# A change to a kernel

A Trainium2 kernel in raw Bass. Each change is traced through the code before it is run; then its result is given, and at the end why.

## The inputs

From the reference program:

~~~python
kernel_name = 'mk_decoder_postln_d1_seqx_r4_9ef18f'
~~~

The reference program's inputs, by name, type and shape:

~~~text
x: float32 [16, 128, 256]
ctx_1024: float32 [16, 128, 256]
L0_attn_wq_lin: float32 [256, 256]
L0_attn_bq_lin: float32 [256]
L0_attn_wk_lin: float32 [256, 256]
L0_attn_bk_lin: float32 [256]
L0_attn_wv_lin: float32 [256, 256]
L0_attn_bv_lin: float32 [256]
L0_attn_wq_loc: float32 [256, 256]
L0_attn_bq_loc: float32 [256]
L0_attn_wk_loc: float32 [256, 256]
L0_attn_bk_loc: float32 [256]
L0_attn_wv_loc: float32 [256, 256]
L0_attn_bv_loc: float32 [256]
L0_attn_wo: float32 [256, 256]
L0_attn_bo: float32 [256]
L0_attn_wg1: float32 [768, 256]
L0_attn_bg1: float32 [256]
L0_attn_wg2: float32 [256, 256]
L0_attn_bg2: float32 [256]
L0_attn_rel_bias: float32 [129, 16]
L0_attn_ln_g: float32 [256]
L0_attn_ln_b: float32 [256]
L0_xattn_Wq: float32 [256, 256]
L0_xattn_Wk: float32 [256, 256]
L0_xattn_Wv: float32 [256, 256]
L0_xattn_Wo: float32 [256, 256]
L0_ffn_router_weight: float32 [32, 256]
L0_ffn_router_bias: float32 [32]
L0_ffn_gate_w: float32 [32, 128, 256]
L0_ffn_up_w: float32 [32, 128, 256]
L0_ffn_down_w: float32 [32, 256, 128]
L0_ffn_shared_gate_w: float32 [256, 256]
L0_ffn_shared_up_w: float32 [256, 256]
L0_ffn_shared_down_w: float32 [256, 256]
~~~

## The kernel

This version passes the check below. Parts that the changes do not touch are left out, as marked.

~~~python
from contextlib import ExitStack
import concourse.bass as bass
import numpy as np
from concourse import mybir
F32 = mybir.dt.float32
F16 = mybir.dt.float16
ALU = mybir.AluOpType
ACT = mybir.ActivationFunctionType
AX_X = mybir.AxisListType.X
U32 = mybir.dt.uint32
P = 128
D = 256
KT = D // P
NB = 16
NH = 16
HD = D // NH
HALF = 32
NG = 4
GH = NH // NG
# ... lines 20 to 24 left out
EI = 128
# ... lines 26 to 40 left out
C_WG1, C_WG2, C_WO = 1536, 2304, 2560
W1COLS = 2816
C_XQ, C_XK, C_XV, C_XO = 0, 256, 512, 768
# ... lines 44 to 54 stand in the diff
    return [2 * g, 2 * g + 1, NH // 2 + 2 * g, NH // 2 + 2 * g + 1]
def wait(eng, sem, value):
    if not isinstance(value, int) or value > 0:
        eng.wait_ge(sem, value)
# ... lines 59 to 66 left out
    def wait(self, pe, use, n):
        i = n + self.lags[use]
        for order in self.orders:
            k = order.index(use) if use in order else 0
            while use in order and i + k // len(order) >= 0:
                k -= 1
                prev = order[k % len(order)]
                tile = i + k // len(order) - self.lags[prev]
                if 0 <= tile < NB:
                    pe.wait_ge(self.emptied[prev], self.reads.get(prev, 1) * (tile + 1))
                    break
def at(n):
    return bass.ds(n, 1)
def decoder_kernel(nc, x, ctx_t, wcat, vecs, rowvecs, rel_bias, consts, masks, experts, rbias_d, out):
    es = ExitStack()
    with es:
# ... lines 83 to 85 left out
        def sem(name):
            stage_sems.append(nc.alloc_semaphore(name=name))
            return stage_sems[-1]
        banks = [es.enter_context(nc.psum_tensor(f"bank{i}", [P, 512], F32)) for i in range(8)]
        xs = sb("xs", [P, NB, D])
        hT = sb("hT", [P, NB, 2, KT, P], F16)
        w2_hi = sb("w2_hi", [P, KT, W2COLS], F16)
        w2_lo = sb("w2_lo", [P, KT, W2COLS], F16)
        ident = sb("ident", [P, P])
        par = sb("par", [P, 2])
        vec = sb("vec", [P, NVEC])
# ... lines 97 to 103 stand in the diff
        w_lo_done, w_lo_late = sem("w_lo_done"), sem("w_lo_late")
        parq_ready, bo_ready = sem("parq_ready"), sem("bo_ready")
        setup = sem("setup")
        halfbg_ready = sem("halfbg_ready")
        pad_set, padded = sem("pad_set"), sem("padded")
        x_rows = nc.dram_tensor("x_rows", ((NE * BLOCKS + 1) * P, RW), U32, kind="Internal").ap()
        y_rows = nc.dram_tensor("y_rows", (NDEST, D), F32, kind="Internal").ap()
        x_tiles = x.rearrange("b p d -> p b d")
        w_tiles = wcat.rearrange("(k p) c -> p k c", p=P)
        lasting = len(stage_sems)
        with ExitStack() as st:
            def s1(name, shape, dt=F32):
                return sb(name, shape, dt, st)
            w_hi = s1("w_hi", [P, KT, W1COLS], F16)
            w_lo = s1("w_lo", [P, KT, W1COLS], F16)
            w_parts = ((w_hi, w2_hi), (w_lo, w2_lo))
            wst = s1("wst", [P, WB, KT, WCHUNK])
            rel = s1("rel", [P, NG, GH, P])
            rows = s1("rows", [P, 5 * D])
# ... lines 123 to 135 left out
            share, bo2 = s1("share", [P, P], F16), s1("bo2", [P, 2 * D], F16)
# ... lines 137 to 168 left out
            def wait_split(eng, c):
                if c >= NPROJ:
                    eng.wait_ge(w_lo_late, c - NPROJ + 1)
                else:
                    wait(eng, w_lo_done, c + 1)
            def pieces_at(i, table):
                return table.get(i, ())
            o_bank, shared_banks = banks[4], banks[0:4] + banks[5:8]
            LAGS = {"PJ3": 3, "P0": 4, "PJ4": 2, "P1": 4, "KV0": 4, "KV1": 4, "PJ1": 3, "TT": 5, "WO": 7, "S0": 3, "S1": 3, "S2": 3,
                    "S3": 3, "Z2": 6, "P2": 4, "PJ2": 2, "PJ5": 2, "T": 0, "P3": 4, "Z1": 5, "NUM": 4}
            ORDERS = [["PJ4", "S3"],
                      ["KV0", "WO", "Z2", "Z1"],
                      ["S2", "NUM"],
                      ["PJ1", "PJ2", "P3"],
                      ["P0", "S0", "PJ5"],
                      ["P1", "S1", "T"],
                      ["PJ3", "KV1", "TT", "P2"]]
# ... lines 186 to 189 left out
            wait_turn = Turns(ORDERS, LAGS, {"Z1": 2, "Z2": 2, "PJ1": 2, "PJ3": 2, "PJ4": 2, "PJ5": 2}, emptied).wait
            k_bank = room["PJ5"][:, 0:KT * P].rearrange("p (k t) -> p k t", k=KT)
# ... lines 192 to 207 left out
            mixa, mixb, mixhi_r, mixlo_r = sem("mixa"), sem("mixb"), sem("mixhi_r"), sem("mixlo_r")
            ln2_stat, ln2_mv, ln2_var, ln2_rstd = sem("ln2_stat"), sem("ln2_mv"), sem("ln2_var"), sem("ln2_rstd")
            x1_ready = sem("x1_ready")
# ... lines 211 to 232 stand in the diff
                    pool.memset(padrow[:, D:D + 1], PAD_DEST).then_inc(pad_set, 1)
                    pool.memset(padrow[:].bitcast(F32)[:, D + 1:D + 2], 0.0).then_inc(pad_set, 1)
                    pool.memset(neghalf[:], -0.5).then_inc(setup, 1)
                    pool.memset(share[:], 2.0 / P).then_inc(setup, 1)
                    pool.memset(vlin[:, :, D:D + 1], 1.0).then_inc(setup, 1)
# ... lines 238 to 245 stand in the diff
                        cs = slice(col, col + width)
                        pool.tensor_tensor(w_parts[1][t][:, :, cs], wst[:, c % WB, :, 0:width], w_parts[0][t][:, :, cs], ALU.subtract
                                           ).then_inc(w_lo_late, 1)
# ... lines 249 to 256 left out
                    def hTlo(n):
                        if live(n):
                            pool.wait_ge(hThi_ready, n + 1)
                            pool.tensor_tensor(hT[:, n, 1], hTf[:, n % 2], hT[:, n, 0], ALU.subtract).then_inc(hTlo_ready, 1)
# ... lines 261 to 268 left out
                    def ma(n):
                        if live(n):
# ... lines 271 to 273 left out
                            pool.tensor_tensor(gt[:, s], gt[:, s], ldif[:, s], ALU.mult).then_inc(mixa, 1)
# ... lines 275 to 288 left out
                    def ld(n):
                        if live(n):
# ... lines 291 to 293 left out
                            pool.tensor_tensor(ldif[:, s], lwTf[:, s, 0:2], lwTf[:, s, 2:4], ALU.subtract).then_inc(ldif_r, 1)
                    def lwlo(n):
                        if live(n):
# ... lines 297 to 299 left out
                            pool.tensor_tensor(lwT_lo[:, s], lwTf[:, s], lwT_hi[:, s], ALU.subtract).then_inc(lwlo_r, 1)
                    def mlo(n):
                        if live(n):
# ... lines 303 to 306 left out
                            pool.tensor_tensor(mix_lo[:, s], mix[:, s], mix_hi[:, s], ALU.subtract).then_inc(mixlo_r, 1)
                    def kqn(n):
                        if live(n):
                            s = n % 2
                            pool.wait_ge(emptied["PJ1"], 2 * n + 1)
                            pool.wait_ge(emptied["PJ3"], 2 * (n + 1))
                            wait(pool, kq_ex, n - 1)
                            pool.tensor_scalar(kq_neg[:, s], kq[:, s], 0.0, None, ALU.min).then_inc(kq_min, 1)
                    def z1lo(n):
                        if live(n):
# ... lines 317 to 319 left out
                            pool.tensor_tensor(z1_lo[:, s], z1f[:, s], z1_hi[:, s], ALU.subtract).then_inc(z1lo_r, 1)
                    def vlo(n):
                        if live(n):
# ... lines 323 to 325 left out
                            pool.tensor_tensor(vloc_lo[:, s, :, 0:HD], vloc[:, s].rearrange("p (h d) -> p h d", h=NH), vloc_hi[:, s, :, 0:HD],
                                               ALU.subtract).then_inc(vlo_r, 1)
                    def xn_(n):
                        if live(n):
# ... lines 330 to 332 left out
                            pool.tensor_scalar(xn[:, s], xs[:, n], mv[:, s, 0:1], rstd[:, s], ALU.subtract, ALU.mult).then_inc(xn_ready, 1)
                    def x1(n):
                        if live(n):
                            s = n % 2
                            pool.wait_ge(ln2_rstd, n + 1)
                            pool.tensor_scalar(xs[:, n], yt[:, s], mv2[:, s, 0:1], rstd2[:, s], ALU.subtract, ALU.mult).then_inc(x1_ready, 1)
# ... lines 339 to 345 left out
                    for i in range(NB + 8):
# ... lines 347 to 361 left out
                        for c in pieces_at(i, POOL_PIECES):
                            low_part(c)
                @block.scalar
                def _(act):
                    def high_part(c):
# ... lines 367 to 376 stand in the diff
                            wait(act, hTlo_ready, n - 1)
                            for k in range(KT):
# ... lines 379 to 386 left out
                    def vhi(n):
                        if live(n):
                            s = n % 2
                            act.wait_ge(emptied["PJ2"], n + 1)
# ... lines 391 to 398 left out
                    def qhi(n):
                        if live(n):
                            act.wait_ge(filled["PJ4"], n + 1)
                            wait(act, sc_ps[NG - 1], n - 1)
                            for k in range(KT):
                                act.activation(q_hi[:, n % 2, k], room["PJ4"][:, k * P:(k + 1) * P], ACT.Identity,
                                               bias=vec[:, V_BQLOC + k:V_BQLOC + k + 1]).then_inc(qhi_r, 1)
                    def kfh(n):
                        if live(n):
                            act.wait_ge(filled["PJ5"], n + 1)
                            wait(act, parq_ready, 1 - n)
# ... lines 410 to 418 left out
                    def exps(n, g):
                        if live(n):
                            act.wait_ge(sc_part[g], (GH - 1) * (n + 1))
                            act.wait_ge(sc_rd[g], n + 1)
                            for j in range(GH):
                                done = act.activation(sc[:, g, j], sc[:, g, j], ACT.Exp, bias=mn[:, n % 2, g, j:j + 1], scale=-1.0)
                            done.then_inc(sc_exp[g], 1)
# ... lines 426 to 452 left out
                            wait(act, filled["Z2"], n - 1)
                            act.activation(z1_hi[:, n % 2], z1f[:, n % 2], ACT.Copy).then_inc(z1hi_r, 1)
# ... lines 455 to 460 stand in the diff
                                act.activation(gt[:, n % 2, k], room["Z2"][:, k * P:(k + 1) * P], ACT.Tanh,
                                               bias=halfbg2[:, k:k + 1], scale=0.5).then_inc(emptied["Z2"], 1)
                    for i in range(NB + 6):
# ... lines 464 to 483 left out
                        for c in pieces_at(i, ACT_PIECES):
                            high_part(c)
                @block.vector
                def _(dve):
                    def low_part(c):
                        t, col, width = W_PIECES[c]
                        dve.wait_ge(w_hi_done, c + 1)
# ... lines 491 to 515 stand in the diff
                            wait(dve, xn_ready, n - 1)
                            dve.bn_aggr(mv[:, s], stats[:, s]).then_inc(ln_mv, 1)
# ... lines 518 to 533 stand in the diff
                        if live(n):
                            dve.wait_ge(filled["PJ3"], n + 1)
                            wait(dve, filled["NUM"], n - 1)
                            for k in range(KT):
                                dve.tensor_scalar(kq[:, n % 2, D + k * P:D + (k + 1) * P], room["PJ3"][:, k * P:(k + 1) * P],
                                                  vec[:, V_BQLIN + k:V_BQLIN + k + 1], None, ALU.add).then_inc(emptied["PJ3"], 1)
# ... lines 540 to 544 left out
                    def qlo(n):
                        if live(n):
# ... lines 547 to 549 left out
                            for k in range(KT):
                                dve.scalar_tensor_tensor(q_lo[:, s, k], room["PJ4"][:, k * P:(k + 1) * P], vec[:, V_BQLOC + k:V_BQLOC + k + 1],
                                                         q_hi[:, s, k], ALU.add, ALU.subtract).then_inc(emptied["PJ4"], 1)
                    def kfl(n):
                        if live(n):
# ... lines 555 to 557 left out
                            for b in range(2):
                                dve.scalar_tensor_tensor(k_lo[:, s, :, b], k_bank, parq[:, b:b + 1], k_hi[:, s, :, b], ALU.mult, ALU.subtract
                                                         ).then_inc(emptied["PJ5"], 1)
# ... lines 561 to 566 stand in the diff
                                dve.tensor_tensor_reduce(
                                    out=sc[:, g, j], in0=sc_bank[g][:, j * P:(j + 1) * P], in1=rel[:, g, j],
                                    scale=-1.0, scalar=-NEG, op0=ALU.add, op1=ALU.min, accum_out=mn[:, n % 2, g, j:j + 1]
                                ).then_inc(sc_rd[g] if j == GH - 1 else sc_part[g], 1)
                    def p_low(n, g):
                        if live(n):
                            dve.wait_ge(pThi_r[g], n + 1)
                            wait(dve, pv_ps, NG * n + g - 1)
                            dve.tensor_tensor(pT_lo[:, g % 2], pT_bank[g][:].rearrange("p (h k) -> p h k", h=GH), pT_hi[:, g % 2],
                                              ALU.subtract).then_inc(pT_rd[g], 1)
# ... lines 577 to 581 left out
                    def lw1(n):
                        if live(n):
# ... lines 584 to 586 left out
                            dve.tensor_tensor(lw[:, s, 1].rearrange("p (h d) -> p h d", h=NH), o_heads[:, :, 0:HD],
                                              rsum[:, s].unsqueeze(2).to_broadcast([P, NH, HD]), ALU.mult).then_inc(pv_rd, 1)
                    def lw0(n):
                        if live(n):
# ... lines 591 to 599 left out
                            dve.tensor_scalar(lw[:, s, 0], room["NUM"][:, 0:D], rden[:, s], None, ALU.mult).then_inc(emptied["NUM"], 1)
                    def yt_(n):
                        if live(n):
# ... lines 603 to 605 left out
                            dve.scalar_tensor_tensor(yt[:, s], xs[:, n], 4.0, room["WO"][:, 0:D], ALU.mult, ALU.add).then_inc(emptied["WO"], 1)
# ... lines 607 to 615 left out
                    for i in range(NB + 8):
# ... lines 617 to 631 left out
                        lw0(i - 5)
                        rs(i - 5)
                        p_low(i - 4, 0)
# ... lines 635 to 646 stand in the diff
                            pe.wait_ge(emptied["PJ4"], 2 * (n + 1))
                            pe.wait_ge(emptied["PJ5"], 2 * (n + 1))
                            for j in range(NG):
                                wait_turn(pe, f"S{j}", n)
                            for m in range(KT):
                                for t, (qq, kk) in enumerate(((q_hi, k_hi), (q_hi, k_lo), (q_lo, k_hi))):
                                    for j in range(NG):
                                        r = slice(32 * j, 32 * j + 32)
                                        done = pe.matmul(sc_bank[j][:, m * 2 * P:(m + 1) * 2 * P], qq[r, s, m],
                                                         kk[r, s, m].rearrange("p b t -> p (b t)"), start=t == 0, stop=t == 2)
                                        if m == KT - 1 and t == 2:
                                            done.then_inc(sc_ps[j], 1)
# ... lines 659 to 665 left out
                    def weighted(n, g):
                        if live(n):
# ... lines 668 to 672 left out
                            for j, h in enumerate(group_heads(g)):
                                for t, (pp, vv) in enumerate(((pT_hi, vloc_hi), (pT_hi, vloc_lo), (pT_lo, vloc_hi))):
                                    last = pe.matmul(o_bank[:, h * (HD + 1):(h + 1) * (HD + 1)], pp[:, g % 2, j], vv[:, s, h],
                                                     start=t == 0, stop=t == 2)
                            last.then_inc(pv_ps, 1)
# ... lines 678 to 683 stand in the diff
                                for k in range(KT):
                                    last = pe.matmul(room[u][:, 0:width], hT[:, n, hp, k], w[:, k, col:col + width], start=t == 0, stop=t == 5)
                                    t += 1
                            last.then_inc(filled[u], 1)
# ... lines 688 to 693 stand in the diff
                            for m in range(KT):
                                if bias:
                                    pe.matmul(room[u][:, m * P:(m + 1) * P], bo2[:, D + m * P:D + (m + 1) * P], share[:], start=True, stop=False)
                                t = 0
                                for w, hp in ((w_hi, 0), (w_lo, 0), (w_hi, 1)):
                                    for k in range(KT):
                                        last = pe.matmul(room[u][:, m * P:(m + 1) * P], w[:, k, col + m * P:col + (m + 1) * P], hT[:, n, hp, k],
# ... lines 701 to 710 left out
                    def kv(n):
                        if live(n):
                            s = n % 2
                            pe.wait_ge(kq_ready, n + 1)
                            pe.wait_ge(emptied["PJ1"], 2 * (n + 1))
# ... lines 716 to 738 left out
                    def gate1(n):
                        if live(n):
                            s = n % 2
                            wait_turn(pe, "Z1", n)
                            if n == 0:
                                pe.wait_ge(w_lo_late, N1 - NPROJ)
                            pe.wait_ge(lwlo_r, n + 1)
                            for m in range(KT):
                                t = 0
                                for w, hp in ((w_hi, 0), (w_lo, 0), (w_hi, 1)):
                                    for k in range(6):
                                        part = (lwT_hi, lwT_lo)[hp][:, s, k] if k < 4 else hT[:, n, hp, k - 4]
                                        col = C_WG1 + (k // 2) * D + m * P
                                        last = pe.matmul(room["Z1"][:, m * P:(m + 1) * P], w[:, k % 2, col:col + P], part, start=t == 0, stop=t == 17)
# ... lines 753 to 767 left out
                    def out_proj(n):
                        if live(n):
# ... lines 770 to 775 stand in the diff
                                for k in range(KT):
                                    last = pe.matmul(room["WO"][:, 0:D], m_[:, s, k], w[:, k, C_WO:C_WO + D], start=False, stop=t == 5)
                                    t += 1
                            last.then_inc(filled["WO"], 1)
                    for i in range(NB + 7):
                        weighted(i - 5, 2)
                        feature_major(i - 3, "PJ3", C_QLIN)
                        transposed(i - 4, 0)
                        feature_major(i - 2, "PJ4", C_QLOC)
# ... lines 785 to 787 left out
                        token_major(i - 3, "PJ1", C_KVLIN, 2 * D)
# ... lines 789 to 794 left out
                        token_major(i - 2, "PJ2", C_VLOC, D)
                        weighted(i - 4, 1)
                        feature_major(i - 2, "PJ5", C_KLOC, True)
# ... lines 798 to 805 left out
        c.sem, c.banks, c.x_rows, c.y_rows = sem, banks, x_rows, y_rows
        c.xs, c.xT, c.w_hi, c.w_lo = xs, hT, w2_hi, w2_lo
# ... lines 808 to 823 left out
def chain(eng, sem, per, n):
    done = [0]
    def link(instruction):
        done[0] += 1
        instruction.then_inc(sem, 1)
        eng.wait_ge(sem, per * n + done[0])
        assert done[0] <= per
# ... lines 831 to 833 left out
def cross_attention(nc, c, ctx_t, experts, consts, rbias_d, out):
    sem, banks, xs, w_hi, w_lo, ident, par, neghalf = c.sem, c.banks, c.xs, c.w_hi, c.w_lo, c.ident, c.par, c.neghalf
    ctx_tiles = ctx_t.rearrange("(k p) (b t) -> p k b t", p=P, t=P)
    shared = c
    with ExitStack() as st:
# ... lines 839 to 934 left out
        with nc.Block() as block:
            @block.sync
            def _(sp):
                sp.dma_start(shared.tri[:], consts[:, P:2 * P]).then_inc(rc_in, 16)
                sp.dma_start(shared.first[:], consts[:, 2 * P:2 * P + NE]).then_inc(rc_in, 16)
                sp.dma_start(dest_f[:].rearrange("p n k -> p (n k)"), consts[:, 2 * P + 2 * NE + 1:]).then_inc(rc_in, 16)
                sp.dma_start(shared.rbias[:], rbias_d.rearrange("(a n) -> a n", a=1).broadcast_to([P, NE])).then_inc(rc_in, 16)
                def context(n):
                    if live(n):
                        wait(sp, clo_r, n - 1)
                        sp.dma_start(cst[:, n % 2], ctx_tiles[:, :, n]).then_inc(ctx_in[n % 2], 16)
                def expert(n, k):
                    if live(n):
                        wait(sp, we_lo_done[k], n)
                        sp.dma_start(east[:, k], experts[:, n * 2 + k]).then_inc(we_in[k], 16)
                def spread_rows(n):
                    if live(n):
                        q = n % RR
                        sp.wait_ge(xhl_lo, n + 1)
                        wait(sp, shared.scattered[q], 16 * TOPK * (n // RR))
                        sp.dma_start(rows4[:, q, :, 0:D], xhl[:, n % 4].bitcast(U32).rearrange("p s d -> p (s d)").unsqueeze(1).to_broadcast([P, TOPK, D])
# ... lines 956 to 962 left out
            def _(pool):
# ... lines 964 to 966 left out
                def c_low(n):
                    if live(n):
# ... lines 969 to 971 left out
                        pool.tensor_tensor(c_lo[:, n % 2], cst[:, n % 2], c_hi[:, n % 2], ALU.subtract).then_inc(clo_r, 1)
                def x1_low(n):
                    if live(n):
                        pool.wait_ge(x1hi_r, n + 1)
                        pool.tensor_tensor(x1[:, n % 2, 1], xs[:, n], x1[:, n % 2, 0], ALU.subtract).then_inc(x1lo_r, 1)
                def we_low(n, k):
                    if live(n):
                        pool.wait_ge(we_hi_done[k], n + 1)
                        pool.tensor_tensor(shared.we_lo[:, n * 2 + k], east[:, k], shared.we_hi[:, n * 2 + k], ALU.subtract).then_inc(we_lo_done[k], 1)
                def ao_low(n):
                    if live(n):
                        pool.wait_ge(aohi_r, n + 1)
                        pool.tensor_tensor(aox[:, n % 2, 1], ao[:, n % 2], aox[:, n % 2, 0], ALU.subtract).then_inc(aolo_r, 1)
# ... lines 985 to 992 left out
                def xhl_low(n):
                    if live(n):
                        pool.wait_ge(xhl_hi, n + 1)
                        pool.tensor_tensor(xhl[:, n % 4, 1], xs[:, n], xhl[:, n % 4, 0], ALU.subtract).then_inc(xhl_lo, 1)
# ... lines 997 to 1018 left out
            def _(act):
# ... lines 1020 to 1026 left out
                def x1_high(n):
                    if live(n):
                        wait(act, filled["XT"], n - 1)
                        act.activation(x1[:, n % 2, 0], xs[:, n], ACT.Copy).then_inc(x1hi_r, 1)
# ... lines 1031 to 1055 left out
                def exps(n, g):
                    if live(n):
                        act.wait_ge(xmn_r[g], n + 1)
                        wait(act, xpT_ps[g], n)
                        for j in range(GH):
                            done = act.activation(scx[:, g, j], sc_bank[g][:, j * P:(j + 1) * P], ACT.Exp, bias=mnx[:, n % 2, g, j:j + 1],
                                                  scale=-1.0)
                        done.then_inc(xsc_exp[g], 1)
# ... lines 1064 to 1078 left out
                def xhl_high(n):
                    if live(n):
# ... lines 1081 to 1083 left out
                        act.activation(xhl[:, n % 4, 0], xs[:, n], ACT.Copy).then_inc(xhl_hi, 1)
# ... lines 1085 to 1116 left out
            def _(dve):
# ... lines 1118 to 1126 left out
                def p_low(n, g):
                    if live(n):
                        dve.wait_ge(xpThi_r[g], n + 1)
                        wait(dve, xpv_ps, NG * n + g - 1)
                        dve.tensor_tensor(pTx_lo[:, g % 2], pT_bank[g][:].rearrange("p (h k) -> p h k", h=GH), pTx_hi[:, g % 2],
                                          ALU.subtract).then_inc(xpT_rd[g], 1)
                def xk_low(n):
                    if live(n):
                        wait(dve, xsc_ps[NG - 1], n - 1)
                        dve.wait_ge(xkhi_r, 2 * (n + 1))
                        for b in range(2):
                            dve.scalar_tensor_tensor(xk_lo[:, n % 2, :, b], features("XPK"), par[:, b:b + 1], xk_hi[:, n % 2, :, b],
                                                     ALU.mult, ALU.subtract).then_inc(emptied["XPK"], 1)
                def xq_low(n):
                    if live(n):
                        dve.wait_ge(xqhi_r, n + 1)
                        dve.scalar_tensor_tensor(xq_lo[:, n % 2], features("XPQ"), -QK_SCALE, xq_hi[:, n % 2], ALU.mult, ALU.subtract
                                                 ).then_inc(emptied["XPQ"], 1)
                def xv_low(n):
                    if live(n):
                        dve.wait_ge(xvhi_r, n + 1)
                        dve.tensor_tensor(xv_lo[:, n % 2, :, 0:HD], of_heads("XPV"), xv_hi[:, n % 2, :, 0:HD], ALU.subtract).then_inc(emptied["XPV"], 1)
# ... lines 1149 to 1153 left out
                def ao_(n):
                    if live(n):
                        dve.wait_ge(xpv_rec, n + 1)
                        wait(dve, aolo_r, n - 1)
                        dve.tensor_tensor(ao[:, n % 2].rearrange("p (h d) -> p h d", h=NH), o_heads[:, :, 0:HD],
                                          rsx[:, n % 2].unsqueeze(2).to_broadcast([P, NH, HD]), ALU.mult).then_inc(xpv_rd, 1)
# ... lines 1160 to 1168 left out
                def x2(n):
                    if live(n):
                        s = n % 2
                        dve.wait_ge(xln_rstd, n + 1)
                        dve.tensor_scalar(xs[:, n], room["XWO"][:, 0:D], xmv[:, s, 0:1], xrstd[:, s], ALU.subtract, ALU.mult).then_inc(x2_ready, 1)
# ... lines 1174 to 1191 left out
                def picks(n):
                    if live(n):
# ... lines 1194 to 1198 left out
                        link(dve.tensor_tensor(cand[:, s, 0:NE].rearrange("p (g e) -> p g e", g=NGRP),
                                               sfc[:, s].rearrange("p (g e) -> p g e", g=NGRP),
                                               gmask[:, s].unsqueeze(2).to_broadcast([P, NGRP, EG]), ALU.mult))
# ... lines 1202 to 1210 left out
                def weights(n):
                    if live(n):
                        s = n % 2
                        link = chain(dve, weight_step, WEIGHT_STEPS, n)
                        link(dve.scalar_tensor_tensor(wraw[:, s], cout[:, s, 0:NE], TAKEN, score[:, s], ALU.is_equal, ALU.mult,
# ... lines 1216 to 1218 left out
                        link(dve.tensor_scalar(wt[:, s], wraw[:, s], winv[:, s], ROUTE_SCALE, ALU.mult, ALU.mult))
                def places(n):
                    if live(n):
# ... lines 1222 to 1226 left out
                        link(dve.tensor_tensor(ykey[:, s], slots[:, s], selc[:, s], ALU.mult))
# ... lines 1228 to 1269 left out
            def _(pe):
# ... lines 1271 to 1273 left out
                W = (w_hi, w_lo)
# ... lines 1275 to 1309 left out
                def scores(n, g):
                    if live(n):
# ... lines 1312 to 1316 left out
                        for m in range(KT):
                            for t, (qq, kk) in enumerate(((xq_hi, xk_hi), (xq_hi, xk_lo), (xq_lo, xk_hi))):
                                for j in (g, g + 1):
                                    r = slice(32 * j, 32 * j + 32)
                                    done = pe.matmul(sc_bank[j][:, m * 2 * P:(m + 1) * 2 * P], qq[r, s, m],
                                                     kk[r, s, m].rearrange("p b t -> p (b t)"), start=t == 0, stop=t == 2)
                                    if m == KT - 1 and t == 2:
                                        done.then_inc(xsc_ps[j], 1)
# ... lines 1325 to 1395 left out
def expert_layer(nc, c, consts, out):
    sem, banks, xs, W, ident, neghalf = c.sem, c.banks, c.xs, (c.w_hi, c.w_lo), c.ident, c.neghalf
    E = (c.we_hi, c.we_lo)
    CT = 2
    NCH = NB // CT
    CW = CT * P
    U = 4
    G = 16
# ... lines 1404 to 1407 left out
    with ExitStack() as st:
# ... lines 1409 to 1418 left out
        after = s3("after", [P, NE])
# ... lines 1420 to 1467 left out
        GT_BANK = [b[:].bitcast(F16)[:, 0:2 * D].rearrange("p (s k t) -> p s k t", s=2, k=KT) for b in banks[6:8]]
        GU_BANK, DN_BANK = banks[0:4], banks[4:6]
        def xg_word(dt, q, w):
            return xg[:, q, D + w:D + w + 1].bitcast(dt)
        with nc.Block() as block_:
            @block_.sync
            def _(sp):
                sp.dma_start(known[:], consts[:, 2 * P + NE:2 * P + 2 * NE + 1]).then_inc(k_in, 16)
                sp.wait_ge(fill_r, 1)
                for half_ in range(2):
                    _, rows = nc.values_load_multi_w_load_instructions(
                        fill_row[0:1, half_ * NE // 2:(half_ + 1) * NE // 2], engines=[mybir.EngineType.SP], min_val=0, max_val=NE * CAP - P,
                        skip_runtime_bounds_check_because="an expert's rows start at a multiple of CAP and are at most CAP - P")
                    for v in rows:
                        sp.dma_start(c.x_rows[bass.ds(v, P), :], c.padrow[:]).then_inc(filled, 16)
                for q in range(RR):
                    sp.wait_ge(c.scattered[q], 16 * TOPK * len(range(q, NB, RR)))
                sp.wait_ge(c.padded, 16)
                sp.wait_ge(filled, 16 * NE)
                sp.wait_ge(tab_ready, 2)
                for n in range(NT):
                    if n % G == 0:
                        _, rows = nc.values_load_multi_w_load_instructions(
                            tile_row[0:1, n:n + G], engines=[mybir.EngineType.SP], min_val=0, max_val=NE * CAP,
                            skip_runtime_bounds_check_because="the table's rows are at most NE * CAP")
                    if n >= G:
                        m = n - G
                        sp.wait_ge(stored[m % YO], 16 * (m // YO + 1))
                    sp.dma_start(xg[:, n % G], c.x_rows[bass.ds(rows[n % G], P), :]).then_inc(gathered[n % G], 16)
                for q in range(YO):
                    sp.wait_ge(stored[q], 16 * NT // YO)
# ... lines 1499 to 1556 left out
            def _(dve):
# ... lines 1558 to 1585 left out
                def shared_chunk(i, p, h):
# ... lines 1587 to 1597 left out
                    if live(n, NCH):
                        dve.wait_ge(sd_ps, n + 1)
                        some = slice(n * CT, n * CT + CT)
# ... lines 1601 to 1644 left out
            def _(pe):
                def products(o, lhs, rhs, tiles, width):
                    for m in range(tiles):
                        t = 0
                        for x_, y_ in ((0, 0), (0, 1), (1, 0)):
                            for k in range(KT):
                                done = pe.matmul(o[:, m * width:(m + 1) * width], lhs(x_, k, m), rhs(y_, k, m),
# ... lines 1652 to 1654 left out
                def shared_chunk(i, p, h):
# ... lines 1656 to 1662 left out
                    if live(n, NCH):
                        H = (sh_hi, sh_lo)
# ... lines 1665 to 1675 left out
                def tile(i, s, h):
# ... lines 1677 to 1689 left out
                    if live(n, NT):
                        pe.wait_ge(gathered[n % G], 16 * (n // G + 1))
                        wait(pe, gt_r, n - 1)
                        for part in range(2):
                            for k in range(KT):
                                done = pe.transpose(GT_BANK[n % 2][:, part, k], xg[:].bitcast(F16)[:, n % G, (part * KT + k) * P:(part * KT + k + 1) * P],
# ... lines 1696 to 1698 left out
                    if live(n, NT):
                        e = owners[n]
                        H = (eh_hi, eh_lo)
                        pe.wait_ge(ehlo_r, n + 1)
                        wait(pe, yo_r, n - 1)
                        for t, (x_, y_) in enumerate(((0, 0), (0, 1), (1, 0))):
                            done = pe.matmul(DN_BANK[n % 2][:, 0:D], H[x_][:, n % U], E[y_][:, at(e), 4 * EI:6 * EI].rearrange("p a w -> p (a w)"),
# ... lines 1706 to 1719 left out
def host_arrays(a):
    L, X, F = "L0_attn_", "L0_xattn_", "L0_ffn_"
# ... lines 1722 to 1728 left out
    rowvecs = np.concatenate([a[L + n] for n in ("bk_lin", "bv_lin", "bv_loc", "bo", "bk_loc")])
# ... lines 1730 to 1732 left out
    rel = np.stack([relpad[h][apart] for g in range(NG) for h in group_heads(g)], axis=1).reshape(P, NH * P)
# ... lines 1734 to 1746 left out
~~~

## The check

Each version is built for the chip and then run in the instruction-level simulator with its race detector on. The run must end, and the outputs must be finite and agree with the reference within bounds. A version can fail by a data race, a semaphore race, a deadlock, NaN or inf, wrong values, a read of memory that it has not written, or a refusal by the build. The simulator fills memory that was never written with NaN and refuses most reads of bytes that still belong to an earlier tile.

## Change 1, to the kernel above

~~~diff
--- before.py
+++ after.py
@@ -44,11 +44,13 @@
 C_SG, C_SU, C_SD = 1024, 1280, 1536
 C_RT, W2COLS = 1792, 1824
 WCHUNK = 256
-WB = 4
+WB = 6
 NPROJ = C_WG1 // WCHUNK
-ACT_PIECES = {**{k: (6 + k,) for k in range(5)}, **{k: (k + 1,) for k in range(10, 18)}}
-POOL_PIECES = {**{k: (5 + k,) for k in range(1, 6)}, **{k: (k - 2,) for k in range(13, 21)}}
-W_PIECES = [(0, c, WCHUNK) for c in range(0, W1COLS, WCHUNK)] + [(1, c, 228) for c in range(0, W2COLS, 228)]
+FIRST_PIECES = (4, 2, 5, 3, 0, 1)
+DVE_PIECES = {0: (0,), 1: (1, 2), 2: (3, 4, 5)}
+ACT_PIECES = {0: (2, 3), 1: (4, 5), 2: (6,), 3: (7, 8), 4: (9, 10), **{k: (k + 1,) for k in range(10, 18)}}
+POOL_PIECES = {3: (6,), 4: (7, 8), 5: (9, 10), **{k: (k - 2,) for k in range(13, 21)}}
+W_PIECES = [(0, c * WCHUNK, WCHUNK) for c in (*FIRST_PIECES, *range(NPROJ, W1COLS // WCHUNK))] + [(1, c, 228) for c in range(0, W2COLS, 228)]
 N1 = W1COLS // WCHUNK
 V_G, V_B, V_BQLIN, V_BQLOC, V_BKLOC, V_BG1, V_BG2, NVEC = 0, 2, 4, 6, 8, 10, 12, 14
 def group_heads(g):
@@ -97,7 +99,8 @@
         neghalf = sb("neghalf", [P, 1])
         padrow = sb("padrow", [P, RW], U32)
         x_in = [sem(f"x_in{c}") for c in range(4)]
-        const_in = sem("const_in")
+        x_first = sem("x_first")
+        const_in, rows_in = sem("const_in"), sem("rows_in")
         rel_in = sem("rel_in")
         w_in = [sem(f"w_in{c}") for c in range(WB)]
         w_hi_done = sem("w_hi_done")
@@ -211,22 +214,28 @@
             with nc.Block() as block:
                 @block.sync
                 def _(sp):
-                    sp.dma_start(xs[:, 0:4, :], x_tiles[:, 0:4, :]).then_inc(x_in[0], 16)
+                    def piece(c):
+                        t, col, width = W_PIECES[c]
+                        wait_split(sp, c - WB)
+                        sp.dma_start(wst[:, c % WB, :, 0:width], w_tiles[:, :, t * W1COLS + col:t * W1COLS + col + width]).then_inc(w_in[c % WB], 16)
+                    sp.dma_start(xs[:, 0], x_tiles[:, 0]).then_inc(x_first, 16)
                     sp.dma_start(ident[:], consts[:, 0:P]).then_inc(const_in, 16)
                     sp.dma_start(vec[:], vecs).then_inc(const_in, 16)
                     sp.dma_start(par[:], masks).then_inc(const_in, 16)
+                    sp.dma_start(xs[:, 1:4, :], x_tiles[:, 1:4, :]).then_inc(x_in[0], 16)
+                    for c in range(3, NPROJ):
+                        piece(c)
+                    sp.dma_start(xs[:, 4:8, :], x_tiles[:, 4:8, :]).then_inc(x_in[1], 16)
                     sp.dma_start(rows[:], rowvecs.rearrange("(a n) -> a n", a=1).broadcast_to([P, 5 * D])
-                                 ).then_inc(const_in, 16)
+                                 ).then_inc(rows_in, 16)
+                    sp.dma_start(rel[:].rearrange("p g h k -> p (g h k)"), rel_bias).then_inc(rel_in, 16)
+                    for c in range(NPROJ, len(W_PIECES)):
+                        piece(c)
+                        if c in (8, 10):
+                            k = {8: 2, 10: 3}[c]
+                            sp.dma_start(xs[:, 4 * k:4 * k + 4, :], x_tiles[:, 4 * k:4 * k + 4, :]).then_inc(x_in[k], 16)
                     sp.wait_ge(pad_set, 3)
                     sp.dma_start(x_rows[NE * CAP:NE * CAP + P, :], padrow[:]).then_inc(padded, 16)
-                    for c, (t, col, width) in enumerate(W_PIECES):
-                        wait_split(sp, c - WB)
-                        sp.dma_start(wst[:, c % WB, :, 0:width], w_tiles[:, :, t * W1COLS + col:t * W1COLS + col + width]).then_inc(w_in[c % WB], 16)
-                        if c == 3:
-                            sp.dma_start(rel[:].rearrange("p g h k -> p (g h k)"), rel_bias).then_inc(rel_in, 16)
-                        if c in (1, 2, 5):
-                            k = {1: 1, 2: 2, 5: 3}[c]
-                            sp.dma_start(xs[:, 4 * k:4 * k + 4, :], x_tiles[:, 4 * k:4 * k + 4, :]).then_inc(x_in[k], 16)
                 @block.gpsimd
                 def _(pool):
                     pool.memset(padrow[:, 0:D], 0).then_inc(pad_set, 1)
@@ -238,8 +247,6 @@
                     pool.memset(vloc_hi[:, :, :, HD:HD + 1], 1.0).then_inc(setup, 1)
                     pool.memset(vloc_lo[:, :, :, HD:HD + 1], 0.0).then_inc(setup, 1)
                     pool.wait_ge(setup, 5)
-                    pool.wait_ge(const_in, 64)
-                    pool.wait_ge(parq_ready, 1)
                     def low_part(c):
                         t, col, width = W_PIECES[c]
                         pool.wait_ge(w_hi_done, c + 1)
@@ -367,10 +374,12 @@
                         t, col, width = W_PIECES[c]
                         act.wait_ge(w_in[c % WB], 16 * (c // WB + 1))
                         act.activation(w_parts[0][t][:, :, col:col + width], wst[:, c % WB, :, 0:width], ACT.Copy).then_inc(w_hi_done, 1)
-                    for c in range(NPROJ):
+                    for c in range(3):
+                        t, col, width = W_PIECES[c]
+                        act.dma_start(wst[:, c % WB, :, 0:width], w_tiles[:, :, t * W1COLS + col:t * W1COLS + col + width]).then_inc(w_in[c % WB], 16)
+                    for c in range(2):
                         high_part(c)
-                    act.wait_ge(const_in, 64)
-                    act.wait_ge(halfbg_ready, 1)
+                    act.wait_ge(const_in, 48)
                     def hTf_(n):
                         if live(n):
                             act.wait_ge(filled["T"], n + 1)
@@ -455,6 +464,7 @@
                     def gt_(n):
                         if live(n):
                             act.wait_ge(filled["Z2"], n + 1)
+                            wait(act, halfbg_ready, 1 - n)
                             wait(act, mixb, n - 1)
                             wait(act, mixhi_r, n - 1)
                             for k in range(KT):
@@ -491,25 +501,24 @@
                         cs = slice(col, col + width)
                         dve.tensor_tensor(w_parts[1][t][:, :, cs], wst[:, c % WB, :, 0:width], w_parts[0][t][:, :, cs], ALU.subtract
                                           ).then_inc(w_lo_done, 1)
-                    for c in range(NPROJ):
-                        low_part(c)
-                    dve.wait_ge(const_in, 64)
+                    dve.wait_ge(const_in, 48)
                     dve.tensor_scalar(halfbg2[:], vec[:, V_BG2:V_BG2 + 2], 0.5, None, ALU.mult).then_inc(halfbg_ready, 1)
                     dve.tensor_scalar(parq[:], par[:], QK_SCALE, None, ALU.mult).then_inc(parq_ready, 1)
-                    for at, times in ((0, 2.0), (D, 1.0)):
-                        some = slice(at, at + D)
-                        dve.tensor_scalar(bo2[:, some], rows[:, 3 * D + at:4 * D + at], times, None, ALU.mult).then_inc(bo_ready, 1)
-                    dve.wait_ge(bo_ready, 2)
-                    for at, times in ((0, 2.0), (D, 1.0)):
-                        some = slice(at, at + D)
-                        dve.scalar_tensor_tensor(bo2[P // 2:, some], rows[P // 2:, 3 * D + at:4 * D + at], times, bo2[P // 2:, some],
-                                                 ALU.mult, ALU.subtract).then_inc(bo_ready, 1)
-                    dve.wait_ge(rel_in, 16)
+                    def bo_parts():
+                        dve.wait_ge(rows_in, 16)
+                        for at, times in ((0, 2.0), (D, 1.0)):
+                            some = slice(at, at + D)
+                            dve.tensor_scalar(bo2[:, some], rows[:, 3 * D + at:4 * D + at], times, None, ALU.mult).then_inc(bo_ready, 1)
+                        dve.wait_ge(bo_ready, 2)
+                        for at, times in ((0, 2.0), (D, 1.0)):
+                            some = slice(at, at + D)
+                            dve.scalar_tensor_tensor(bo2[P // 2:, some], rows[P // 2:, 3 * D + at:4 * D + at], times, bo2[P // 2:, some],
+                                                     ALU.mult, ALU.subtract).then_inc(bo_ready, 1)
                     def st1(n):
                         if live(n):
                             s = n % 2
-                            if n % 4 == 0:
-                                dve.wait_ge(x_in[n // 4], 16)
+                            if n < 2 or n % 4 == 0:
+                                dve.wait_ge(x_in[n // 4] if n else x_first, 16)
                             wait(dve, ln_mv, n - 1)
                             dve.bn_stats(stats[:, s], xs[:, n]).then_inc(ln_stat, 1)
                             dve.wait_ge(ln_stat, n + 1)
@@ -518,16 +527,19 @@
                     def kqa(n):
                         if live(n):
                             dve.wait_ge(filled["PJ1"], n + 1)
+                            wait(dve, rows_in, 16 * (1 - n))
                             wait(dve, filled["NUM"], n - 1)
                             dve.tensor_tensor(kq[:, n % 2, 0:D], room["PJ1"][:, 0:D], rows[:, 0:D], ALU.add).then_inc(emptied["PJ1"], 1)
                     def vlin_(n):
                         if live(n):
                             dve.wait_ge(filled["PJ1"], n + 1)
+                            wait(dve, rows_in, 16 * (1 - n))
                             wait(dve, filled["KV1"], n - 1)
                             dve.tensor_tensor(vlin[:, n % 2, 0:D], room["PJ1"][:, D:2 * D], rows[:, D:2 * D], ALU.add).then_inc(emptied["PJ1"], 1)
                     def vloc_(n):
                         if live(n):
                             dve.wait_ge(filled["PJ2"], n + 1)
+                            wait(dve, rows_in, 16 * (1 - n))
                             wait(dve, vlo_r, n - 1)
                             dve.tensor_tensor(vloc[:, n % 2], room["PJ2"][:, 0:D], rows[:, 2 * D:3 * D], ALU.add).then_inc(emptied["PJ2"], 1)
                     def kqb(n):
@@ -561,6 +573,7 @@
                     def maxes(n, g):
                         if live(n):
                             dve.wait_ge(sc_ps[g], n + 1)
+                            wait(dve, rel_in, 16 * (1 - n))
                             wait(dve, pT_ps[g], n)
                             wait(dve, sc_exp[g], n - 1)
                             for j in range(GH):
@@ -635,12 +648,15 @@
                         lw1(i - 5)
                         qlo(i - 2)
                         p_low(i - 4, 1)
+                        for c in pieces_at(i, DVE_PIECES):
+                            low_part(c)
+                        if i == 5:
+                            bo_parts()
                 @block.tensor
                 def _(pe):
-                    pe.wait_ge(const_in, 64)
-                    pe.wait_ge(w_lo_done, NPROJ)
+                    pe.wait_ge(const_in, 48)
                     pe.wait_ge(setup, 5)
-                    pe.wait_ge(bo_ready, 4)
+                    pieces_of = {"PJ4": 1, "PJ2": 2, "PJ5": 3, "PJ3": 4, "PJ1": 6}
                     def scores(n):
                         if live(n):
                             s = n % 2
@@ -678,6 +694,7 @@
                     def token_major(n, u, col, width):
                         if live(n):
                             wait_turn(pe, u, n)
+                            wait(pe, w_lo_done, pieces_of[u] * (1 - n))
                             pe.wait_ge(hTlo_ready, n + 1)
                             t = 0
                             for hp, w in ((0, w_hi), (0, w_lo), (1, w_hi)):
@@ -688,6 +705,7 @@
                     def feature_major(n, u, col, bias=False):
                         if live(n):
                             wait_turn(pe, u, n)
+                            wait(pe, w_lo_done, pieces_of[u] * (1 - n))
                             pe.wait_ge(hTlo_ready, n + 1)
                             if bias:
                                 wait(pe, bo_ready, 4 * (1 - n))
@@ -770,6 +788,7 @@
                             s = n % 2
                             wait_turn(pe, "WO", n)
                             pe.wait_ge(mixlo_r, n + 1)
+                            wait(pe, bo_ready, 4 * (1 - n))
                             pe.matmul(room["WO"][:, 0:D], share[:], bo2[:, 0:D], start=True, stop=False)
                             t = 0
                             for m_, w in ((mix_hi, w_hi), (mix_hi, w_lo), (mix_lo, w_hi)):
~~~

### Trace

1. The diff, in order.
- Constants: `WB` 4→6, so `wst` has six slots; new `FIRST_PIECES` and `DVE_PIECES`; changed `ACT_PIECES`, `POOL_PIECES`, `W_PIECES`.
- Semaphores `x_first` and `rows_in` are added; `const_in` now counts 48.
- sync: x tile 0 alone, then consts, x tiles 1-3, pieces 3-5, x 4-7, rows, rel, pieces 6 on, padrow last.
- gpsimd: the waits on `const_in` and `parq_ready` go.
- scalar: issues the DMAs of pieces 0-2, splits 0 and 1 up front; `halfbg_ready` moves into `gt_`.
- vector: the up-front `low_part` loop goes; `bo2` work becomes `bo_parts()`; `st1`, `kqa`, `vlin_`, `vloc_` and `maxes` get waits on DMAs; at each trip's end `pieces_at(i, DVE_PIECES)`, and `bo_parts()` at `i == 5`.
- tensor: the waits `w_lo_done, NPROJ` and `bo_ready, 4` at the head go; `pieces_of` counts per projection; `out_proj` waits on `bo_ready`.

2. Piece tables. `W1COLS // WCHUNK` = 11 and 1824/228 = 8, so pieces 0-18. ACT: 0, 1 up front, then 2,3 / 4,5 / 6 / 7,8 / 9,10, then trips 10-17 give 11-18. That is each once and ascending, so `w_hi_done` counts in piece order. DVE: 0 / 1,2 / 3,4,5. Pool: 6 / 7,8 / 9,10, then trips 13-20 give 11-18 inside `range(NB + 8)`. The counts agree.

3. Slots of `wst`. Could piece 6 overwrite slot 0 while piece 0 is still read? `wait_split(sp, c - WB)` with c = 6 gives `w_lo_done` >= 1, posted by `low_part(0)`, itself behind `w_hi_done` >= 1. For c = 3, the argument is -3, value -2, and `wait` skips it. For c = 12, `w_lo_late` >= 1 is Pool's piece 6. c = 18 waits `w_lo_late` >= 7, pool piece 12. Reuse is ordered. On `w_in[0]` the first 16 come from the ACT queue and the second from SP, but the second DMA is issued only after the first 16 were seen, so no two DMAs in flight share a slot semaphore.

4. DMA from the scalar queue: `act.dma_start(wst..., w_tiles...)` is HWDGE with no cast, which the Trainium skill's DMA page allows from ACT. The piece widths are 256 there, and `wst` is F32. `wst` grows by 2·KT·256·4 = 4096 bytes a partition; the total cannot be formed from the printed lines.

5. x loads. `st1(0)` waits `x_first` 16; `st1(1)` waits `x_in[0]` 16, which covers tiles 1-3; `st1(2)` and `st1(3)` follow on the same in-order engine; `st1(4)` waits `x_in[1]`. `x_in[2]` comes after piece 8, whose wait is `w_lo_done` >= 3 (DVE trip 1), and `x_in[3]` after piece 10, `w_lo_done` >= 5 (DVE trip 2). DVE needs those at trips 8 and 12. No circle there.

6. Readers of the constants. `rows` is read by `kqa`, `vlin_`, `vloc_` behind `rows_in` 16 at n = 0, and by `bo_parts` behind its own wait. `rel` is read in `maxes` behind `wait(dve, rel_in, 16 * (1 - n))`. `halfbg2` is read in `gt_` behind `halfbg_ready`. `parq` is read by `kfh` behind `parq_ready`. `vec` on ACT and DVE lies behind `const_in` 48: three DMAs of 16, all of which must land. Pool's printed reads do not touch `vec`, `par` or `rows`.

7. Weights on PE. At n = 0, PJ4 needs 1 piece, PJ2 2, PJ5 3, PJ3 4, PJ1 6. PJ4, PJ2, PJ5 run on PE trip 2; DVE has pieces 0-2 done at the end of trip 1. PJ3 and PJ1 run on trip 3; pieces 3-5 come at the end of DVE trip 2. Column constants for the projections are left out, so the mapping from `FIRST_PIECES` to them is not checked.
Does DVE reach the end of trip 2 without PE trip 3? `qlo(0)` needs PJ4(0), a trip 2 product. Nothing printed denies it, provided PE's trip 2 gets through.

8. `bo2` on PE: does PE's trip 2 get through? The calls include `feature_major(i - 2, "PJ5", C_KLOC, True)`. At i = 2, n = 0 and `bias` is True, so the function runs
`if bias: wait(pe, bo_ready, 4 * (1 - n))`, which is `bo_ready` >= 4. `bo_ready` is incremented only by `bo_parts()`: two `tensor_scalar` and two `scalar_tensor_tensor`, four in all. Formerly these ran ahead of DVE's loop. Now they run under `if i == 5`, after every other call of that trip.

9. So DVE must finish trips 0-4, and all of trip 5 up to its end, while PE stands at PJ5(0). What does DVE need on the way? Trip 4 has `p_low(i - 4, 0)` = `p_low(0, 0)`: `dve.wait_ge(pThi_r[g], n + 1)`, that is `pThi_r[0]` >= 1. It subtracts from `pT_bank[0]`, which holds tile 0's transposed probabilities. On PE the transposition is `transposed(i - 4, 0)`, called on trip 4, after PJ5(0) of trip 2 on the same queue. The ACT line that posts `pThi_r` is left out; by its name and by `p_low`'s operands it is the high half of that transposed bank.

10. Can that be reached another way? Probabilities of tile 0 need `scores(0)`, which waits `pe.wait_ge(emptied["PJ5"], 2 * (n + 1))`, = 2. `emptied["PJ5"]` is posted by `kfl(0)`, which reads `k_bank`, that is `room["PJ5"]`, filled only by PJ5(0). `exps(0, g)` waits `sc_part[g]` and `sc_rd[g]`, posted by `maxes(0, g)`, and that waits `sc_ps[g]` >= 1, posted only in `scores`. All of it lies behind PE's stalled wait. `p_low(0, 1)` at the end of trip 4, and `lw1(0)` and `lw0(0)` in trip 5, lie there too, all before `bo_parts()`.

11. Might a reading of trips be off, with `bo_parts` before the need? `lw0(i - 5)` and `lw1(i - 5)` at i = 5 act on tile 0, and `lw1` reads `o_heads` from `weighted(0, g)`, called on PE from trip 4 on. So even if `p_low(0, ·)` were free, trip 5 itself uses attention output of tile 0, whose keys are PJ5(0). The circle is: PE at `bo_ready` >= 4 → DVE `bo_parts` → DVE `p_low(0, 0)` → ACT → PE beyond PJ5(0). It does not depend on timing, as each engine takes its own stream in order.

12. Remaining places. `out_proj` also waits `bo_ready` 4, but at WO's lag of 7, so trip 5 would have suited that use alone; the key bias is the use that comes too early. `gate1(0)` waits `w_lo_late` 5, at PE trip 5, and Pool gives pieces 9, 10 at the end of its trip 5; the surrounding Pool order is left out. The padrow write moves to the end of sync's stream and `padded` is waited for only in `expert_layer`.

13. Weighing. The stall at PJ5(0) is certain on every schedule: PE holds at `bo_ready` >= 4 on trip 2 and DVE stops no later than `p_low(0, 0)` on trip 4. No output is reached before it, and no race was found in the slots or loads ahead of it. A refusal for space from the added 4096 bytes remains a small possibility. The forecast is a hang.

Verdict before the run: it deadlocks (chance of passing: 4 in 100).

### Result

The version deadlocked.

~~~text
DeadlockException: Deadlock detected!
simulate(): machine quiescent with 42 timeline(s) still parked — deadlock:
  core 0 I-137: parked on SemWait { wait: SyncWait { sync_type: semaphore, id: 190, ant_name: Some("vhi_r"), wait_mode: sem_ge_imm, wait_value: Some(1), wait_reg: None }, receive_overhead_ns: 35 }
  core 0 I-2320: parked on SemWait { wait: SyncWait { sync_type: semaphore, id: 177, ant_name: Some("khi_r"), wait_mode: sem_ge_imm, wait_value: Some(2), wait_reg: None }, receive_overhead_ns: 7 }
  core 0 I-3775: parked on SemWait { wait: SyncWait { sync_type: semaphore, id: 118, ant_name: Some("bo_ready"), wait_mode: sem_ge_imm, wait_value: Some(4), wait_reg: None }, receive_overhead_ns: 29 }
[cut]
~~~

## Trying a fix

Steps 8 and 9 found it. I-3775's `bo_ready` 4 is step 8's wait; I-2320's `khi_r` 2 is likely `kfl(0)`, an earlier stop than `p_low(0, 0)`. The message is cut. `bo_parts()` belongs directly behind trip 1's pieces, which PJ5(0) already awaits as `w_lo_done` 3.

~~~diff
--- before.py
+++ after.py
@@ -651,5 +651,5 @@
                         for c in pieces_at(i, DVE_PIECES):
                             low_part(c)
-                        if i == 5:
+                        if i == 1:
                             bo_parts()
                 @block.tensor
~~~

PE passes `w_lo_done` 3 before it asks for `bo_ready` 4, so the vector engine reaches the end of trip 1 without PJ5(0). `bo_parts()` there needs only `rows_in` 16, and sync issues that load before piece 6, its first piece with a wait. No count or allocation changes. Left-out readers of constants on Pool, the left-out column constants and a later stall hidden so far remain the risk; the odds still favour a pass. Chance of passing: 88 in 100.

The patched version passed the check.

The run confirms that `bo_parts()` at `i == 1` cures the circle; the patched version was not run on a chip. Part of the delay for `rows` is given up: DVE now waits for its load at the end of trip 1, ahead of `vloc_(0)`, `kqa(0)` and `vlin_(0)`, which waited for it already and whose calls are left out, and the half that only `out_proj` uses is made early too. The `khi_r` reading guessed at left-out lines.

## Why change 1 failed

Each engine executes its own stream in order, so a wait is satisfiable only if its increments lie behind nothing that the waiting engine has still to do. Before the change, the `bo2` work stood ahead of DVE's loop and needed no product of PE. A chip would hang too: the Trainium skill's page on debugging hangs lists an unsatisfiable set of semaphore waits as a cause (not run).

The trace in hindsight. The forecast was right. Steps 8 to 11 decided it, and they hold.

Step 9 gives `p_low(0, 0)` on trip 4 as DVE's limit; the printed `khi_r` 2 points likely to an earlier stop at `kfl(0)`, which step 13's "no later than" allows. Step 5's trips for `st1`, step 9's ACT line for `pThi_r`, and step 12's trips for `gate1` rest on left-out lines. The result settles the space doubt, as `simulate()` was reached. The patched version leaves the slots of `wst`, the loads and `w_lo_late` as steps 3, 5 and 12 traced them, and it passed.

To carry over. When one-time setup moves from ahead of an engine's loop to a trip inside it, find the earliest trip of every consumer of its semaphore, and check that nothing ahead of the setup in the producer's stream, earlier calls of the same trip included, needs anything behind that consumer's wait. A bundle that serves two consumers under one count must be ready for the earlier one, or be split, here the key bias of PJ5 rather than WO.
